# A change to a kernel

A Trainium2 kernel in raw Bass. Each change is traced through the code before it is run; then its result is given, and at the end why.

## The inputs

From the reference program:

~~~python
kernel_name = 'mk_gnn_preln_d4_gnn_r32_c58b31'
~~~

The reference program's inputs, by name, type and shape:

~~~text
x: float32 [50000, 128]
src: int32 [25000]
dst: int32 [25000]
edge_type_9: int32 [25000]
L0_gnn_W_msg: float32 [128, 128]
L0_gnn_b_msg: float32 [128]
L0_gnn_edge_embed: float32 [9, 128]
L0_gnn_W_ih: float32 [384, 128]
L0_gnn_W_hh: float32 [384, 128]
L0_gnn_b_ih: float32 [384]
L0_gnn_b_hh: float32 [384]
L1_gnn_W: float32 [128, 128]
L1_gnn_virtual_node: float32 [1, 128]
L2_gnn_coeffs_t: float32 [3]
L2_gnn_lin_weight: float32 [3, 128, 128]
L2_gnn_lin_bias: float32 [3, 128]
L2_gnn_att_src: float32 [3, 1, 4, 32]
L2_gnn_att_dst: float32 [3, 1, 4, 32]
L3_gnn_W1_l: float32 [128, 128]
L3_gnn_b1: float32 [128]
L3_gnn_W1_r: float32 [128, 128]
L3_gnn_W2_l: float32 [128, 128]
L3_gnn_b2: float32 [128]
L3_gnn_W2_r: float32 [128, 128]
~~~

## The kernel

This version passes the check below. Parts that the changes do not touch are left out, as marked.

~~~python
import concourse.bass as bass
from concourse import mybir
from concourse.alu_op_type import AluOpType as ALU
from contextlib import ExitStack
F32 = mybir.dt.float32
I32 = mybir.dt.int32
BF16 = mybir.dt.bfloat16
ACT = mybir.ActivationFunctionType
AX_X = mybir.AxisListType.X
P = 128
D = 128
NODES = 50000
EDGES = 25000
TILES = 400
NODES_PAD = P * TILES
REAL_P = NODES // TILES
GROUP = 4
GROUPS = TILES // GROUP
COLS = -(-EDGES // P)
EDGES_PAD = P * COLS
RING = 14
# ... lines 22 to 24 left out
WIDE = 144
SLOTS = WIDE - D
SPLIT = 3
STACK = 2 * SPLIT * SLOTS
HEADS = 4
HD = D // HEADS
XT_W = D + 2 * HEADS
# ... lines 32 to 41 left out
def due(value):
    return not isinstance(value, int) or value > 0
# ... lines 44 to 53 left out
    def sb(self, name, shape, dt=F32):
        return self.stack.enter_context(self.nc.sbuf_tensor(name, shape, dt))
# ... lines 56 to 62 left out
        self.stack.push(lambda kind, *_: self.clear() if kind is None else None)
        return self.stack.enter_context(self.nc.Block())
    def clear(self):
        with self.nc.Block() as block:
            @block.gpsimd
            def _(pool):
                for s in self.sems:
                    pool.sem_clear(s)
def stepper(eng, sem):
    count = [0]
    def step(ins):
        count[0] += 1
        ins.then_inc(sem, 1)
        eng.wait_ge(sem, count[0])
    return step
def earlier(K, **added):
    at = dict(K["counts"])
    for name, count in added.items():
        K["counts"][name] += count
    return at
def rows_by_group(table, width):
    return table.rearrange("(p j) d -> p (j d)", p=P)
def setup(nc, A, K):
    with ExitStack() as st:
        c = Ctx(nc, st)
        cur = c.sb("cur", [P, COLS]); prv = c.sb("prv", [P, COLS]); nxt = c.sb("nxt", [P, COLS])
        cur_i = c.sb("cur_i", [P, COLS], I32); prv_i = c.sb("prv_i", [P, COLS], I32)
        nxt_i = c.sb("nxt_i", [P, COLS], I32); typ_i = c.sb("typ_i", [P, COLS], I32)
        typ = c.sb("typ", [P, COLS]); is_end = c.sb("is_end", [P, COLS]); tmp = c.sb("tmp", [P, COLS])
        iota = c.sb("iota16", [P, 16]); tri = c.sb("tri", [P, P]); tri_t = c.sb("tri_t", [P, P])
        cur_bc = c.sb("cur_bc", [P, 2, P]); small = c.sb("small", [P, 8])
        lw = c.sb("lw", [P, 3, D]); lwt = c.sb("lwt", [P, 3, D]); w2 = c.sb("w2", [P, D])
# ... lines 95 to 101 stand in the diff
        pt = c.ps("pt", [P, 512]); pu = c.ps("pu", [P, 512]); pk = c.ps("pk", [P, 8])
        pw = c.ps("pw", [P, 512]); pe_ = c.ps("pe", [P, 512])
        head = c.sb("head_cols", [P, COLS]); one = c.sb("one_cols", [P, COLS]); count = c.sb("edge_count", [P, COLS])
        deg = c.sb("edge_deg", [P, COLS]); spare = c.sb("spare_rows", [P, COLS])
        s_ld = c.sem("setup_loaded"); s_z = c.sem("zero_ready"); s_cm = c.sem("carry_mask_ready")
        s_cc = c.sem("carry_count_ready"); s_v = c.sem("setup_vector"); s_pe = c.sem("setup_tensor"); s_bc = c.sem("setup_ready")
        s_em = c.sem("setup_emb_ready"); s_gw = c.sem("setup_gru_weights")
        block = c.phase()
        loads = [
            (cur_i, A["dst"][1:1 + EDGES_PAD].rearrange("(p c) -> p c", p=P)),
            (prv_i, A["dst"][0:EDGES_PAD].rearrange("(p c) -> p c", p=P)),
            (nxt_i, A["dst"][2:2 + EDGES_PAD].rearrange("(p c) -> p c", p=P)),
            (K["src_idx"], A["src"].rearrange("(p c) -> p c", p=P)),
            (typ_i, A["etype"].rearrange("(p c) -> p c", p=P)),
# ... lines 116 to 122 stand in the diff
            (spare, A["spare"]),
        ]
        @block.sync
        def _(sp):
            for t, src in loads:
                sp.dma_start(t[:], src).then_inc(s_ld, 16)
            sp.wait_ge(s_z, 1)
            for k in range(TILES * WIDE // CLEAR):
                sp.dma_start(rows_by_group(K["ag_wide"], WIDE)[:, k * CLEAR:(k + 1) * CLEAR],
                             K["zero"][:]).then_inc(K["wide_cleared"], 16)
        @block.vector
        def _(v):
            step = stepper(v, s_v)
            v.memset(K["zero"][:], 0.0).then_inc(s_z, 1)
            step(v.memset(K["ones"][:], 1.0))
            step(v.memset(K["eps"][:], EPS))
            step(v.memset(one[:], 1.0))
            v.wait_ge(s_ld, 16 * len(loads))
            for f, i in ((cur, cur_i), (prv, prv_i), (nxt, nxt_i), (typ, typ_i)):
                step(v.tensor_copy(f[:], i[:]))
            step(v.tensor_tensor(K["same"][:], prv[:], cur[:], ALU.is_equal))
            step(v.tensor_tensor(tmp[:], nxt[:], cur[:], ALU.is_equal))
            step(v.tensor_scalar(is_end[:], tmp[:], -1.0, 1.0, ALU.mult, ALU.add))
            step(v.tensor_scalar(tmp[:], cur[:], -SKIP, None, ALU.add))
            step(v.tensor_tensor(tmp[:], tmp[:], is_end[:], ALU.mult))
            step(v.tensor_scalar(K["dst_idx"][:], tmp[:], SKIP, None, ALU.add))
            step(v.tensor_copy(K["dst_row"][:], cur_i[:]))
            step(v.tensor_scalar(head[:], cur[:], cur[:, 0:1], K["same"][:, 0:1], ALU.is_equal, ALU.mult))
            step(v.tensor_tensor(K["head_end"][:], head[:], is_end[:], ALU.mult))
            step(v.tensor_reduce(small[:, 1:2], K["head_end"][:], AX_X, ALU.max))
            step(v.tensor_tensor(is_end[:], is_end[:], K["valid"][:], ALU.mult))
            step(v.tensor_tensor(cur[:], cur[:], spare[:], ALU.subtract))
            step(v.tensor_tensor(tmp[:], cur[:], is_end[:], ALU.mult))
            step(v.tensor_tensor(K["add_idx"][:], tmp[:], spare[:], ALU.add))
            step(v.tensor_tensor(is_end[:], is_end[:], K["head_end"][:], ALU.subtract))
            step(v.tensor_scalar(is_end[:], is_end[:], 0.0, None, ALU.max))
            step(v.tensor_tensor(tmp[:], cur[:], is_end[:], ALU.mult))
            step(v.tensor_tensor(K["add_idx_whole"][:], tmp[:], spare[:], ALU.add))
            step(v.tensor_tensor(small[:, 7:8], small[:, 1:2], K["valid"][:, 0:1], ALU.mult))
            step(v.tensor_tensor(small[:, 7:8], small[:, 7:8], cur[:, 0:1], ALU.mult))
            step(v.tensor_tensor(K["head_add_idx"][:], small[:, 7:8], spare[:, 0:1], ALU.add))
            step(v.tensor_tensor(cur[:], cur[:], spare[:], ALU.add))
            step(v.tensor_tensor_scan(count[:], K["same"][:], one[:], 0.0, ALU.mult, ALU.add))
            step(v.tensor_scalar(small[:, 2:3], cur[:, 0:1], -SKIP, None, ALU.add))
            step(v.tensor_tensor(small[:, 3:4], small[:, 1:2], small[:, 2:3], ALU.mult))
            step(v.tensor_scalar(K["head_idx"][:], small[:, 3:4], SKIP, None, ALU.add))
            step(v.tensor_scalar(typ[:], typ[:], 0.0, float(TYPES - 1), ALU.max, ALU.min))
            step(v.tensor_tensor(K["onehot"][:], typ[:].unsqueeze(2).to_broadcast([P, COLS, 16]),
                                 iota[:].unsqueeze(1).to_broadcast([P, COLS, 16]), ALU.is_equal))
            step(v.tensor_copy(cur_bc[:, 0, :], cur[:, 0:1].to_broadcast([P, P])))
            step(v.tensor_copy(cur_bc[:, 1, :], cur[:, COLS - 1:COLS].to_broadcast([P, P])))
            for o, w in ((w2[:], lw), (K["w_cat"][:, 0:D], lwt), (acol[:], cols)):
                step(v.tensor_scalar(o, w[:, 0, :], coef[:, 0:1], None, ALU.mult))
                for b in (1, 2):
                    step(v.scalar_tensor_tensor(o, w[:, b, :], coef[:, b:b + 1], o, ALU.mult, ALU.add))
            step(v.tensor_copy(ab[:, 0:D], K["ident"][:]))
            step(v.tensor_scalar(ab[:, D:D + HEADS], blk[:], acol[:, 0:1], None, ALU.mult))
            step(v.tensor_scalar(ab[:, D + HEADS:XT_W], blk[:], acol[:, 1:2], None, ALU.mult))
            step(v.tensor_copy(bias_bc[:], acol[:, 2:3].to_broadcast([P, P])))
            v.tensor_scalar(emb[:], emb[:], bm[:, 0:1], None, ALU.add).then_inc(s_em, 1)
            step(v.tensor_tensor(K["b_rz"][:], bb[:, 0, 0:2], bb[:, 1, 0:2], ALU.add))
            step(v.tensor_copy(K["b_n"][:], bb[:, :, 2]))
            v.tensor_copy(small[:, 4:5], small[:, 3:4]).then_inc(s_bc, 1)
            v.wait_ge(s_pe, 1)
            step(v.scalar_tensor_tensor(K["carry_qp"][:], pt[:, 0:P], cur[:, COLS - 1:COLS], tri[:],
                                        ALU.is_equal, ALU.mult))
            v.tensor_copy(small[:, 5:6], count[:, COLS - 1:COLS]).then_inc(s_cm, 1)
# ... lines 190 to 208 stand in the diff
            step(v.reciprocal(K["inv_edge"][:], deg[:]))
            step(v.tensor_tensor(tmp[:], K["inv_edge"][:], K["head_end"][:], ALU.mult))
            step(v.tensor_reduce(K["inv_head"][:], tmp[:], AX_X, ALU.max))
        @block.tensor
        def _(pe):
            pe.wait_ge(s_bc, 1)
            pe.transpose(pt[:, 0:P], cur_bc[:, 0, :], K["ident"][:])
            pe.transpose(pt[:, P:2 * P], cur_bc[:, 1, :], K["ident"][:])
            pe.matmul(pu[:, 0:2 * HEADS], w2[:], ab[:, D:XT_W], start=True, stop=True)
            pe.matmul(pu[:, 2 * HEADS:2 * HEADS + XT_W], bias_bc[:], ab[:],
                      start=True, stop=True).then_inc(s_pe, 1)
            pe.wait_ge(s_em, 1)
            pe.matmul(pw[:, 0:3 * D], w_msg[:], w_ih[:], start=True, stop=True)
            pe.matmul(pe_[0:STACK, 0:3 * D], emb[:], w_ih[:], start=True, stop=True).then_inc(s_gw, 1)
            pe.wait_ge(s_cm, 1)
            pe.matmul(pk[:, 0:1], K["carry_qp"][:], small[:, 5:6], start=True, stop=True).then_inc(s_cc, 1)
def edge_pass(nc, K, tag, table, sums, width, norm, node_stream=None, mean=False, into=False):
    onehot = width > D
    at = earlier(K, gathered=16 * STEPS, scattered=16 * STEPS, fix_rows=0 if into else 16, fix_written=16)
    g0, sc0 = at["gathered"], at["scattered"]
    with ExitStack() as st:
        c = Ctx(nc, st)
        n = lambda s: f"{tag}_{s}"
        gi = c.sb(n("gather_idx"), [P, RING], I32)
        si = c.sb(n("scatter_idx"), [P, RING], I32)
        g = c.sb(n("rows"), [P, RING, D])
        h = c.sb(n("norm_rows"), [P, RING, D]) if norm else g
        run = c.sb(n("run"), [P, RING, width])
        res = c.sb(n("mean"), [P, RING, width]) if mean else run
        s_res = c.sem(n("mean_done")) if mean else None
        s_hot = c.sem(n("counts_done")) if onehot else None
        bs = c.sb(n("bn"), [P, RING, 6]); mv = c.sb(n("mean_var"), [P, RING, 2])
        sd = c.sb(n("std"), [P, RING]); rs = c.sb(n("rstd"), [P, RING]); nm = c.sb(n("shift"), [P, RING])
        fix = c.sb(n("fix"), [P, width]); fixed = c.sb(n("fixed"), [P, width])
        carry = c.ps(n("carry"), [P, width])
# ... lines 244 to 252 left out
        if stream:
            PER = 7
            REST = GROUPS - STEPS * PER
# ... lines 256 to 270 left out
        if stream:
            @block.sync
            def _(sp):
                rows = rows_by_group(table, D)
                def load(i, m):
# ... lines 276 to 281 left out
                    sp.dma_start(nx[:, m, :], rows[:, bass.ds(q * (GROUP * D), GROUP * D)]).then_inc(s_nx[m], 16)
# ... lines 283 to 363 left out
        def _(v):
# ... lines 365 to 384 left out
            def body(i):
                for half in (0, 1):
# ... lines 387 to 407 left out
                    for k in range(a, a + HALF):
# ... lines 409 to 421 left out
                        if onehot:
                            if due(col):
                                v.wait_ge(s_hot, col)
                            v.scalar_tensor_tensor(run[:, k, D:width], prev[:, D:width], same,
# ... lines 426 to 442 left out
            if node_stream == "colsum":
                v.wait_ge(s_np, GROUPS)
# ... lines 445 to 456 left out
        if norm:
            @block.scalar
            def _(act):
                reg = act.alloc_register(n("act_count"))
                def node_group(i, m):
# ... lines 462 to 465 left out
                    act.copy(nr[:, m, :], K["node_rn"][:, bass.ds(q * (2 * GROUP), 2 * GROUP)]).then_inc(s_nr, 1)
                    act.wait_ge(s_nx[m], i * 16 + 16)
                    act.wait_ge(s_nr, q + 1)
                    for j in range(GROUP):
                        ins = act.activation(nh[:, m, j * D:(j + 1) * D], nx[:, m, j * D:(j + 1) * D], ACT.Relu,
                                             bias=nr[:, m, 2 * j + 1:2 * j + 2], scale=nr[:, m, 2 * j:2 * j + 1])
                        ins.then_inc(s_nh, 1)
                def body(i):
                    for half in (0, 1):
# ... lines 475 to 479 left out
                        act.activation(sd[:, a:a + HALF], mv[:, a:a + HALF, 1], ACT.Sqrt,
                                       bias=K["eps"][:, 0:1]).then_inc(s_sd, 1)
# ... lines 482 to 485 left out
                        for k in range(a, a + HALF):
# ... lines 487 to 490 left out
                            act.activation(h[:, k, :], g[:, k, :], ACT.Relu, bias=nm[:, k:k + 1],
# ... lines 492 to 522 left out
def finish_stats(nc, K, tag):
    with ExitStack() as st:
# ... lines 525 to 531 left out
        def _(act):
            act.activation(sd[:], mv[:, :, 1], ACT.Sqrt, bias=K["eps"][:, 0:1]).then_inc(s_sd, 1)
# ... lines 534 to 539 left out
def gru_nodes(nc, K, x_in, x_out):
    with ExitStack() as st:
# ... lines 542 to 545 left out
        aT = c.sb("gru_aT", [P, 2, GROUP * D]); cT = c.sb("gru_cT", [STACK, 2, GROUP * D], BF16)
        cb = c.sb("gru_counts", [P, 2, GROUP, STACK], BF16); ident_b = c.sb("gru_ident", [P, P], BF16)
# ... lines 548 to 554 left out
        pC = c.ps("gru_pC", [STACK, GROUP * D], BF16)
# ... lines 556 to 574 left out
        def _(sp):
# ... lines 576 to 595 left out
            looped(sp, body, GROUPS // GROUP)
            for q in range(GROUPS - 3, GROUPS):
                store(q, q % GROUP)
            for k in range(GROUP):
                sp.wait_ge(s_o[k], 16 * (GROUPS // GROUP))
            sp.wait_ge(s_clr, 16 * GROUPS)
        @block.gpsimd
        def _(pool):
# ... lines 604 to 621 left out
            def mix(q, b):
                pool.wait_ge(s_n, q + 1)
                pool.tensor_tensor(d[:, b, :], hT[:, b, :], nn[:, b, :], ALU.subtract).then_inc(s_d, 1)
# ... lines 625 to 635 left out
            looped(pool, body, GROUPS // GROUP)
            mix(GROUPS - 2, 0)
            mix(GROUPS - 1, 1)
        @block.scalar
        def _(act):
            def gates(q, b):
                act.wait_ge(s_gr, q + 1)
                act.activation(r[:, b, :], pR[:], ACT.Sigmoid, bias=K["b_rz"][:, 0:1]).then_inc(s_r, 1)
# ... lines 644 to 646 left out
                act.activation(nn[:, b, :], u[:, b, :], ACT.Tanh, bias=K["b_n"][:, 0:1]).then_inc(s_n, 1)
# ... lines 648 to 650 left out
                act.activation(z[:, b, :], pZ[:], ACT.Sigmoid, bias=K["b_rz"][:, 1:2]).then_inc(s_z, 1)
            def copies(q, b):
# ... lines 653 to 655 left out
                act.activation(aT[:, b, :], pB[:], ACT.Identity).then_inc(s_aT, 1)
# ... lines 657 to 666 left out
            looped(act, body, GROUPS // GROUP)
            gates(GROUPS - 1, 1)
        @block.vector
        def _(v):
# ... lines 671 to 673 left out
            def split(i, q, k):
                counts = ag[:, k, :, D:WIDE].unsqueeze(2).to_broadcast([P, GROUP, SPLIT, SLOTS])
                high, low = (cb[:, k % 2, :, a:a + STACK // 2].rearrange("p j (n t) -> p j n t", t=SLOTS)
                             for a in (0, STACK // 2))
# ... lines 678 to 682 left out
                v.tensor_tensor(low, counts, high, ALU.subtract).then_inc(s_lo, 1)
# ... lines 684 to 693 left out
            def add(i, q, k, stored):
                v.wait_ge(s_to, q + 1)
                if due(stored):
                    v.wait_ge(s_o[k], stored)
# ... lines 698 to 734 left out
            looped(v, body, GROUPS // GROUP, peel=2)
            new(GROUPS - 2, 0)
            add(0, GROUPS - 2, GROUP - 2, (GROUPS // GROUP - 1) * 16)
            n_input(GROUPS - 1, 1)
            stats(GROUPS - 2, GROUP - 2)
            new(GROUPS - 1, 1)
            add(0, GROUPS - 1, GROUP - 1, (GROUPS // GROUP - 1) * 16)
            stats(GROUPS - 1, GROUP - 1)
        @block.tensor
        def _(pe):
# ... lines 745 to 766 left out
            def gates(q, b, more=True):
# ... lines 768 to 770 left out
                for p, g, parts, done, free in ((pR, 0, "hic", s_gr, s_r), (pH, 2, "h", s_gh, s_t),
# ... lines 772 to 774 left out
                    for part in parts:
                        w, rhs = {"h": (K["w_hh"], hT), "i": (K["w_in"], aT), "c": (K["emb_in"], cT)}[part]
                        ins = pe.matmul(p[:], w[:, g * D:(g + 1) * D], rhs[:, b, :],
                                        start=(part == parts[0]), stop=(part == parts[-1]))
# ... lines 779 to 799 left out
            looped(pe, body, GROUPS // GROUP)
            gates(GROUPS - 1, 1, more=False)
            back(GROUPS - 1, 1)
def gin_nodes(nc, K, x_in, x_out):
    with ExitStack() as st:
# ... lines 805 to 811 left out
        h2 = c.sb("gin_h2", [P, 2, W]); h2T = c.sb("gin_h2T", [P, 2, W])
        xt = c.sb("gin_xt", [P, GROUP, GROUP, XT_W]); ad = c.sb("gin_ad", [P, GROUP, GROUP, HEADS])
        pA = [c.ps(f"gin_pA{b}", [P, W]) for b in range(2)]; pB = [c.ps(f"gin_pB{b}", [P, W]) for b in range(2)]
        pC = [c.ps(f"gin_pC{b}", [P, W]) for b in range(2)]; pD = [c.ps(f"gin_pD{b}", [P, 2, XT_W]) for b in range(2)]
        s_x = [c.sem(f"gin_x_in{k}") for k in range(GROUP)]; s_a = [c.sem(f"gin_sum_in{k}") for k in range(GROUP)]
        s_o = [c.sem(f"gin_x_out{k}") for k in range(GROUP)]; s_xs = [c.sem(f"gin_xt_out{k}") for k in range(GROUP)]
        s_as = [c.sem(f"gin_ad_out{k}") for k in range(GROUP)]
# ... lines 819 to 822 left out
        s_h2T = c.sem("gin_h2T_done"); s_md = c.sem("gin_xt_product"); s_xt = c.sem("gin_xt_done"); s_ad = c.sem("gin_ad_done")
        block = c.phase()
        xr, ar, xw = rows_by_group(x_in, D), rows_by_group(K["ag"], D), rows_by_group(x_out, D)
        xtw, adw = rows_by_group(K["xt"], XT_W), rows_by_group(K["ad"], HEADS)
        N = GROUPS // GROUP
        @block.sync
        def _(sp):
# ... lines 830 to 836 left out
            looped(sp, body, N)
            for k in range(GROUP):
                sp.wait_ge(s_o[k], 16 * N)
                sp.wait_ge(s_xs[k], 16 * N)
                sp.wait_ge(s_as[k], 16 * N)
        @block.gpsimd
        def _(pool):
# ... lines 844 to 861 left out
            def normalise_new(q, k):
                b = k % 2
                n1 = held(pool, reg, q + 1)
                pool.wait_ge(s_k, 1)
                pool.wait_ge(s_nm, n1)
                if due(q - 1):
                    n2 = held(pool, reg, q - 1)
                    pool.wait_ge(s_k, 1)
                    pool.wait_ge(s_tc, n2)
                for j in range(GROUP):
                    ins = pool.tensor_scalar(h2[:, b, j * D:(j + 1) * D], xo[:, k, j * D:(j + 1) * D],
                                             rs[:, b, j:j + 1], nm[:, b, j:j + 1], ALU.mult, ALU.add)
                ins.then_inc(s_h2, 1)
            def body(i):
                for k in range(GROUP):
                    q = i * GROUP + k
                    normalise(i, q, k)
                    if due(q - 1):
                        normalise_new(q - 2, (k - 2) % GROUP)
            looped(pool, body, N)
            normalise_new(GROUPS - 2, GROUP - 2)
            normalise_new(GROUPS - 1, GROUP - 1)
        @block.scalar
        def _(act):
            def turned(q, b):
                act.wait_ge(s_ta, q + 1)
                act.activation(tT[:, b, :], pA[b][:], ACT.Identity, bias=K["v_col"][:, 0:1]).then_inc(s_tT, 1)
            def deviation(q, b):
                act.wait_ge(s_mv, q + 1)
                if due(q - 1):
                    act.wait_ge(s_rs, q - 1)
                act.activation(sd[:, b, :], mv[:, b, :, 1], ACT.Sqrt, bias=K["eps"][:, 0:1]).then_inc(s_sd, 1)
# ... lines 894 to 899 stand in the diff
            def store_xt(q, k):
                act.wait_ge(s_ad, q + 1)
                act.dma_start(xtw[:, bass.ds(q * (GROUP * XT_W), GROUP * XT_W)].rearrange("p (j w) -> p j w", w=XT_W),
                             xt[:, k, :, :]).then_inc(s_xs[k], 16)
                act.dma_start(adw[:, bass.ds(q * (GROUP * HEADS), GROUP * HEADS)].rearrange("p (j w) -> p j w", w=HEADS),
                             ad[:, k, :, :]).then_inc(s_as[k], 16)
            def body(i):
                for k in range(GROUP):
                    q = i * GROUP + k
                    turned(q, k % 2)
                    if due(q):
# ... lines 911 to 924 stand in the diff
                store_xt(q, q % GROUP)
        @block.vector
        def _(v):
            reg = v.alloc_register("gin_vector")
            v.memset(sd[:], 1.0).then_inc(s_k, 1)
            def add_sums(i, q, k):
                v.wait_ge(s_hn, q + 1)
                v.wait_ge(s_a[k], i * 16 + 16)
                if due(q - 1):
                    v.wait_ge(s_ta, q - 1)
                v.scalar_tensor_tensor(tr[:, k % 2, :], hn[:, k % 2, :], 0.0, ag[:, k, :], ALU.max, ALU.add).then_inc(s_tr, 1)
            def add(q, k, stored):
                v.wait_ge(s_mb, q + 1)
                if due(stored):
                    v.wait_ge(s_o[k], stored)
                if due(q - 3):
                    v.wait_ge(s_h2, q - 3)
                v.scalar_tensor_tensor(xo[:, k, :], pB[k % 2][:], 0.0, x[:, k, :], ALU.max, ALU.add).then_inc(s_xo, 1)
            def stats(q, k):
                b = k % 2
                v.wait_ge(s_xo, q + 1)
                for j in range(GROUP):
                    ins = v.bn_stats(bs[:, b, j, :], xo[:, k, j * D:(j + 1) * D])
                ins.then_inc(s_bn, 1)
                if due(q - 1):
                    v.wait_ge(s_nm, q - 1)
                count = held(v, reg, q + 1)
                v.wait_ge(s_k, 1)
                v.wait_ge(s_bn, count)
                v.bn_aggr(mv[:, b, 0, :], bs[:, b, 0, :])
                for j in range(1, GROUP):
                    ins = v.bn_aggr(mv[:, b, j, :], bs[:, b, j, :])
                ins.then_inc(s_mv, 1)
            def scale(q, b):
                v.wait_ge(s_sd, q + 1)
                if due(q - 1):
                    v.wait_ge(s_h2, q - 1)
# ... lines 962 to 977 stand in the diff
                    add_sums(i, q, k)
# ... lines 979 to 986 stand in the diff
            last = GROUPS - 1
# ... lines 988 to 995 stand in the diff
            def turn(q, b):
                pe.wait_ge(s_tr, q + 1)
                if due(q - 1):
                    pe.wait_ge(s_tT, q - 1)
                for j in range(GROUP):
                    ins = pe.transpose(pA[b][:, j * D:(j + 1) * D], tr[:, b, j * D:(j + 1) * D], ident[:])
                ins.then_inc(s_ta, 1)
            def product(q, b):
                pe.wait_ge(s_tT, q + 1)
                if due(q - 1):
                    pe.wait_ge(s_xo, q - 1)
                for j in range(GROUP):
                    ins = pe.matmul(pB[b][:, j * D:(j + 1) * D], tT[:, b, j * D:(j + 1) * D], K["w1"][:],
                                    start=True, stop=True)
                ins.then_inc(s_mb, 1)
            def turn_new(q, b):
                pe.wait_ge(s_h2, q + 1)
                if due(q - 1):
                    pe.wait_ge(s_h2T, q - 1)
                for j in range(GROUP):
                    ins = pe.transpose(pC[b][:, j * D:(j + 1) * D], h2[:, b, j * D:(j + 1) * D], ident[:])
                ins.then_inc(s_tc, 1)
            def transform(q, b):
                pe.wait_ge(s_h2T, q + 1)
# ... lines 1020 to 1027 stand in the diff
                    q = i * GROUP + k
                    turn(q, k % 2)
                    if due(q - 2):
                        turn_new(q - 3, (k - 3) % 2)
                    product(q, k % 2)
                    if due(q - 2):
                        transform(q - 3, (k - 3) % 2)
            looped(pe, body, N)
            for q in range(GROUPS - 3, GROUPS):
                turn_new(q, q % 2)
                transform(q, q % 2)
def gat_gather(nc, K, G):
    at = earlier(K, gathered=16 * STEPS, scattered=16 * STEPS)
    g0, sc0 = at["gathered"], at["scattered"]
    with ExitStack() as st:
        c = Ctx(nc, st)
        gi = c.sb("gat_src", [P, RING], I32); di = c.sb("gat_dst", [P, RING], I32)
        g = c.sb("gat_rows", [P, RING, XT_W]); a = c.sb("gat_alpha", [P, RING, HEADS])
        s_start = c.sem("gat_start"); s_gi = c.sem("gat_src_ready"); s_di = c.sem("gat_dst_ready")
        s_g = K["gather_sems"]; s_a = K["scatter_sems"]
        s_cp = c.sem("gat_row_kept"); s_al = c.sem("gat_alpha_kept")
        block = c.phase()
        @block.gpsimd
        def _(pool):
            reg = pool.alloc_register("gat_pool")
            pool.memset(a[:], 0.0).then_inc(s_start, 1)
            pool.wait_ge(s_start, 1)
            def body(i):
                for k in range(RING):
                    if k % HALF == 0:
                        if due(i):
                            for kk in range(k, k + HALF):
# ... lines 1060 to 1073 left out
                    pool.indirect_dma_start(g[:, k, :], None, K["xt"], bass.IndirectOffsetOnAxis(gi[:, k:k + 1], 0),
                                            bounds_check=NODES_PAD - 1, oob_is_err=False).then_inc(s_g[k], 16)
                    pool.indirect_dma_start(a[:, k, :], None, K["ad"], bass.IndirectOffsetOnAxis(di[:, k:k + 1], 0),
# ... lines 1077 to 1079 left out
        def _(act):
            def body(i):
                for k in range(RING):
                    act.wait_ge(s_start, 1)
                    act.wait_ge(s_g[k], g0 + i * 16 + 16)
                    act.copy(G["rows"][:, bass.ds(i * RING + k, 1), :].rearrange("p a w -> p (a w)"),
# ... lines 1086 to 1096 left out
def gat_weights(nc, K, G):
    with ExitStack() as st:
# ... lines 1099 to 1104 left out
        def _(v):
# ... lines 1106 to 1111 left out
            step(v.tensor_tensor(d[:, 1:COLS, :], top[:, 0:COLS - 1, :], top[:, 1:COLS, :], ALU.subtract))
            step(v.tensor_scalar(d[:], d[:], 0.0, None, ALU.min))
            step(v.tensor_tensor(w[:], al[:], top[:], ALU.subtract))
            v.tensor_copy(pen[:, 0:1], pen[:, 1:2]).then_inc(s_d, 1)
            v.wait_ge(s_e, 2)
            step(v.tensor_tensor(rescale[:], rescale[:], K["same"][:].unsqueeze(2).to_broadcast([P, COLS, HEADS]), ALU.mult))
            for h in range(HEADS):
                step(v.tensor_tensor_scan(al[:, :, h], rescale[:, :, h], w[:, :, h], 0.0, ALU.mult, ALU.add))
            for o, src in ((G["head_den"], al), (G["head_top"], top)):
                step(v.tensor_tensor(d[:], src[:], K["head_end"][:].unsqueeze(2).to_broadcast([P, COLS, HEADS]), ALU.mult))
# ... lines 1122 to 1131 left out
def gat_sum(nc, K, G, x):
    at = earlier(K, scattered=16 * STEPS, fix_written=16)
    sc0 = at["scattered"]
    with ExitStack() as st:
# ... lines 1136 to 1154 left out
        def spread(col):
            return col.unsqueeze(2).to_broadcast([P, HEADS, HD])
# ... lines 1157 to 1193 left out
        def _(v):
# ... lines 1195 to 1197 left out
            def body(i):
                if due(i):
                    v.wait_ge(s_run, i * RING)
                rows = G["rows"][:, bass.ds(i * RING, RING), 0:D].rearrange("p c (h e) -> p c h e", h=HEADS)
                w = G["weight"][:, bass.ds(i * RING, RING), :].unsqueeze(3).to_broadcast([P, RING, HEADS, HD])
                v.tensor_tensor(wr[:].rearrange("p c (h e) -> p c h e", h=HEADS), rows, w, ALU.mult).then_inc(s_w, 1)
# ... lines 1204 to 1229 left out
            v.tensor_copy(tb[:], G["tail_top"][:].unsqueeze(2).to_broadcast([P, HEADS, P])).then_inc(s_tb, 1)
            step(v.tensor_scalar(pen[:], K["carry_pq"][:], -1.0, FAR, ALU.add, ALU.mult))
            v.wait_ge(s_pt, 1)
            step(v.tensor_tensor(cm[:], pt[:], pen[:].unsqueeze(1).to_broadcast([P, HEADS, P]), ALU.add))
            step(v.tensor_reduce(mt[:], cm[:], AX_X, ALU.max))
            step(v.tensor_tensor(mt[:], mt[:], G["head_top"][:], ALU.max))
            v.tensor_copy(mb[:], mt[:].unsqueeze(2).to_broadcast([P, HEADS, P])).then_inc(s_mb, 1)
            step(v.tensor_tensor(hs[:], G["head_top"][:], mt[:], ALU.subtract))
            v.wait_ge(s_pm, 1)
            for h in range(HEADS):
                ins = v.tensor_scalar(dd[:, h, :], pm[:, h, :], G["tail_top"][:, h:h + 1], 0.0, ALU.subtract, ALU.max)
            ins.then_inc(s_dd, 1)
            v.wait_ge(s_ex, 2)
            v.tensor_tensor(ge[:], ge[:], K["carry_qp"][:].unsqueeze(1).to_broadcast([P, HEADS, P]), ALU.mult).then_inc(s_ge, 1)
# ... lines 1244 to 1267 left out
def sage_first(nc, K, x_in, u_out, y_out):
    with ExitStack() as st:
# ... lines 1270 to 1281 left out
        s_aT = c.sem("s1_aT_done"); s_mc = c.sem("s1_product"); s_hA = c.sem("s1_h1_done"); s_md = c.sem("s1_product2")
# ... lines 1283 to 1286 left out
        N = GROUPS // GROUP
        @block.sync
        def _(sp):
# ... lines 1290 to 1304 left out
            looped(sp, body, N)
            for q in range(GROUPS - 3, GROUPS):
                store(q, q % GROUP)
            for k in range(GROUP):
                sp.wait_ge(s_uo[k], 16 * N)
                sp.wait_ge(s_yo[k], 16 * N)
        @block.gpsimd
        def _(pool):
            reg = pool.alloc_register("s1_pool")
            def body(i):
                for k in range(GROUP):
# ... lines 1316 to 1334 left out
                    pool.tensor_tensor(xb[:, k, :].rearrange("p (j d) -> p j d", d=D),
                                       x[:, k, :].rearrange("p (j d) -> p j d", d=D),
                                       K["b2_bc"][:].unsqueeze(1).to_broadcast([P, GROUP, D]), ALU.add).then_inc(s_xb, 1)
            looped(pool, body, N)
        @block.scalar
        def _(act):
            def body(i):
                for k in range(GROUP):
# ... lines 1343 to 1348 left out
                    act.activation(hA[:, k % 2, :], pC[:], ACT.Relu, bias=K["b1"][:, 0:1]).then_inc(s_hA, 1)
            def copy_u(q, k, stored):
                act.wait_ge(s_md, q + 1)
                if due(stored):
                    act.wait_ge(s_uo[k], stored)
                act.activation(uo[:, k, :], pU[k % 2][:], ACT.Identity).then_inc(s_u, 1)
            looped(act, body, N, peel=2)
            copy_u(GROUPS - 1, GROUP - 1, (N - 1) * 16)
        @block.vector
        def _(v):
            v.memset(aT[:], 0.0).then_inc(s_k, 1)
            v.wait_ge(s_k, 1)
            def add(q, k, stored):
                v.wait_ge(s_md, q + 1)
                v.wait_ge(s_xb, q + 1)
                if due(stored):
                    v.wait_ge(s_yo[k], stored)
# ... lines 1366 to 1373 left out
            looped(v, body, N, peel=2)
            add(GROUPS - 1, GROUP - 1, (N - 1) * 16)
        @block.tensor
        def _(pe):
            def second(q, k):
# ... lines 1379 to 1386 left out
                ins.then_inc(s_md, 1)
            def body(i):
                for k in range(GROUP):
                    q = i * GROUP + k
                    b = k % 2
                    pe.wait_ge(s_hn, q + 1)
                    if due(q):
                        pe.wait_ge(s_hT, q)
                    for j in range(GROUP):
                        ins = pe.transpose(pA[:, j * D:(j + 1) * D], hn[:, b, j * D:(j + 1) * D], K["ident"][:])
                    ins.then_inc(s_ta, 1)
                    pe.wait_ge(s_a[k], i * 16 + 16)
                    if due(q):
                        pe.wait_ge(s_aT, q)
                    for j in range(GROUP):
                        ins = pe.transpose(pB[:, j * D:(j + 1) * D], ag[:, k, j * D:(j + 1) * D], K["ident"][:])
                    ins.then_inc(s_tb, 1)
                    if due(q):
                        second(q - 1, k - 1)
                    pe.wait_ge(s_hT, q + 1)
                    pe.matmul(pC[:], K["w1r"][:], hT[:, b, :], start=True, stop=False)
                    pe.wait_ge(s_aT, q + 1)
                    pe.matmul(pC[:], K["w1l"][:], aT[:, b, :], start=False, stop=True).then_inc(s_mc, 1)
            looped(pe, body, N)
            second(GROUPS - 1, GROUP - 1)
def program(nc, A, out):
    with ExitStack() as st:
        c = Ctx(nc, st)
        K = {"counts": dict(gathered=0, scattered=0, fix_rows=0, fix_written=0)}
        for name, shape in (("ident", [P, P]), ("ones", [P, 1]), ("eps", [P, 1]), ("real", [P, 1]), ("valid", [P, COLS]),
                            ("same", [P, COLS]), ("carry_qp", [P, P]), ("carry_pq", [P, P]),
                            ("node_mv", [P, 2 * TILES]), ("node_rn", [P, 2 * TILES]), ("inv_edge", [P, COLS]), ("inv_head", [P, 1]),
# ... lines 1419 to 1428 stand in the diff
        K["scatter_sems"] = [c.sem(f"scattered{k}") for k in range(RING)]
        K["fix_sems"] = [c.sem("fix_rows"), c.sem("fix_written")]
        K["head_idx"] = c.sb("head_idx", [P, 1], I32); K["head_add_idx"] = c.sb("head_add_idx", [P, 1], I32)
        def dram(name, width):
            return nc.dram_tensor(name, [NODES_PAD, width], F32, kind="Internal").ap()
        K["ag_wide"], K["ag"] = dram("sums_wide", WIDE), dram("sums", D)
        K["xt"], K["ad"] = dram("gat_rows_t", XT_W), dram("gat_alpha_t", HEADS)
        x1, x2, u = (dram(n, D) for n in ("x1", "x2", "u_rows"))
        K["wide_cleared"] = c.sem("wide_cleared")
        with ExitStack() as s0:
            K["onehot"] = s0.enter_context(nc.sbuf_tensor("onehot", [P, COLS, 16], F32))
            K["zero"] = s0.enter_context(nc.sbuf_tensor("zero", [P, CLEAR], F32))
            setup(nc, A, K)
            edge_pass(nc, K, "e0", A["x"], K["ag_wide"], WIDE, True, "stats")
        finish_stats(nc, K, "f0")
        gru_nodes(nc, K, A["x"], x1)
        finish_stats(nc, K, "f1")
        edge_pass(nc, K, "e1", x1, K["ag"], D, True, "colsum")
        gin_nodes(nc, K, x1, x2)
        with ExitStack() as s2:
            G = {"rows": s2.enter_context(nc.sbuf_tensor("edge_rows", [P, COLS, XT_W], F32))}
            for name in ("alpha", "top", "rescale", "weight"):
                G[name] = s2.enter_context(nc.sbuf_tensor("edge_" + name, [P, COLS, HEADS], F32))
            for name in ("head_den", "head_top", "tail_den", "tail_top"):
                G[name] = s2.enter_context(nc.sbuf_tensor(name, [P, HEADS], F32))
            gat_gather(nc, K, G)
            gat_weights(nc, K, G)
            gat_sum(nc, K, G, x2)
        edge_pass(nc, K, "e3", x2, K["ag"], D, True, "stats", mean=True)
        finish_stats(nc, K, "f3")
        sage_first(nc, K, x2, u, out)
        edge_pass(nc, K, "e4", u, out, D, False, mean=True, into=True)
def kernel(**inputs):
    import numpy as np
    import concourse.bacc as bacc
    from concourse.bass_utils import run_bass_kernel_spmd as run
    a = {k: np.asarray(v) for k, v in inputs.items()}
    pad_e = EDGES_PAD - EDGES
    q = np.arange(P)
    e = np.arange(EDGES_PAD)
    def by_partition(v, parts):
        return np.ascontiguousarray(v.reshape(parts, D).T)
    arrays = {
        "x": np.pad(a["x"], ((0, NODES_PAD - NODES), (0, 0))),
        "src": np.pad(a["src"], (0, pad_e)),
        "dst": np.concatenate([np.array([-1], np.int32), a["dst"], np.full(pad_e, PAD_DST, np.int32),
                               np.array([-1], np.int32)]),
        "etype": np.pad(a["edge_type_9"], (0, pad_e)),
        "ident": np.eye(P, dtype=np.float32),
        "iota": np.tile(np.arange(16, dtype=np.float32), (P, 1)),
        "tri": (q[:, None] < q[None, :]).astype(np.float32),
        "tri_t": (q[:, None] > q[None, :]).astype(np.float32),
        "real": (q < NODES // TILES).astype(np.float32)[:, None],
        "valid": (e < EDGES).astype(np.float32).reshape(P, COLS),
        "spare": (NODES + (e % COLS % HALF) * P + e // COLS).astype(np.float32).reshape(P, COLS),
# ... lines 1484 to 1489 stand in the diff
        "w1": a["L1_gnn_W"], "vn": a["L1_gnn_virtual_node"].T,
        "coef": a["L2_gnn_coeffs_t"],
        "lin_w": a["L2_gnn_lin_weight"].transpose(1, 0, 2), "lin_wt": a["L2_gnn_lin_weight"].transpose(2, 0, 1),
        "att_cols": np.stack([a["L2_gnn_att_src"].reshape(3, D).T, a["L2_gnn_att_dst"].reshape(3, D).T,
                              a["L2_gnn_lin_bias"].reshape(3, D).T], 2).transpose(0, 1, 2),
        "w1l": a["L3_gnn_W1_l"].T, "w1r": a["L3_gnn_W1_r"].T,
        "w2lr": np.concatenate([a["L3_gnn_W2_l"].T, a["L3_gnn_W2_r"].T], 1),
        "b1": a["L3_gnn_b1"][:, None], "b2": a["L3_gnn_b2"],
    }
    arrays = {"in_" + k: np.ascontiguousarray(v) for k, v in arrays.items()}
    nc = bacc.Bacc("TRN2", target_bir_lowering=False, num_devices=1)
    A = {k[3:]: nc.dram_tensor(k, v.shape, mybir.dt.from_np(v.dtype), kind="ExternalInput").ap()
         for k, v in arrays.items()}
    out = nc.dram_tensor("out_rows", [NODES_PAD, D], F32, kind="ExternalOutput").ap()
    program(nc, A, out)
    r = run(nc, [arrays], core_ids=[0])
    return r.results[0]["out_rows"][:NODES]
~~~

## The check

Each version is built for the chip and then run in the instruction-level simulator with its race detector on. The run must end, and the outputs must be finite and agree with the reference within bounds. A version can fail by a data race, a semaphore race, a deadlock, NaN or inf, wrong values, a read of memory that it has not written, or a refusal by the build. The simulator fills memory that was never written with NaN and refuses most reads of bytes that still belong to an earlier tile.

## Change 1, to the kernel above

~~~diff
--- before.py
+++ after.py
@@ -95,7 +95,7 @@
         coef = c.sb("coef", [P, 3]); cols = c.sb("att_cols", [P, 3, 3]); acol = c.sb("acol", [P, 3])
         blk = c.sb("blk", [P, HEADS]); ab = c.sb("ab", [P, XT_W]); bias_bc = c.sb("bias_bc", [P, P])
         bm = c.sb("bm", [P, 1]); emb = c.sb("emb_cols", [P, STACK]); w_msg = c.sb("w_msg", [P, D])
-        w_ih = c.sb("w_ih", [P, 3 * D]); part = c.sb("part_mask", [STACK, SPLIT])
+        w_ih = c.sb("w_ih", [P, 3 * D]); part = c.sb("part_mask", [STACK, SPLIT]); pick = c.sb("pick_rows", [STACK, P])
         part_b = c.sb("emb_part", [STACK, 3 * D], BF16); part_f = c.sb("emb_part_f", [STACK, 3 * D])
         rest = c.sb("emb_rest", [STACK, 3 * D]); chosen = c.sb("emb_chosen", [STACK, 3 * D])
         bb = c.sb("bb", [P, 2, 3])
@@ -116,7 +116,7 @@
             (iota, A["iota"]), (tri, A["tri"]), (tri_t, A["tri_t"]), (K["ident"], A["ident"]),
             (lw, A["lin_w"]), (lwt, A["lin_wt"]), (coef, A["coef"].partition_broadcast(P)),
             (cols, A["att_cols"]), (blk, A["blk"]), (bm, A["b_msg"]),
-            (emb, A["emb"]), (w_msg, A["w_msg"]), (w_ih, A["w_ih"]), (part, A["part"]), (K["w_hh"], A["w_hh"]),
+            (emb, A["emb"]), (w_msg, A["w_msg"]), (w_ih, A["w_ih"]), (part, A["part"]), (pick, A["pick"]), (K["w_hh"], A["w_hh"]),
             (bb, A["b_gru"]), (K["w1"], A["w1"]), (K["vn"], A["vn"]), (K["w1l"], A["w1l"]),
             (K["w1r"], A["w1r"]), (K["w2lr"], A["w2lr"]), (K["b1"], A["b1"]),
             (K["b2_bc"], A["b2"].partition_broadcast(P)), (K["real"], A["real"]), (K["valid"], A["valid"]),
@@ -190,19 +190,23 @@
             step(v.scalar_tensor_tensor(K["carry_pq"][:], pt[:, P:2 * P], cur[:, 0:1], tri_t[:],
                                         ALU.is_equal, ALU.mult))
             step(v.tensor_copy(K["w_cat"][:, D:XT_W], pu[:, 0:2 * HEADS]))
-            step(v.tensor_copy(K["xt_bias"][:], pu[:, 2 * HEADS:2 * HEADS + XT_W]))
             v.wait_ge(s_gw, 1)
             step(v.tensor_copy(K["w_in"][:], pw[:, 0:3 * D]))
-            step(v.tensor_copy(rest[:], pe_[0:STACK, 0:3 * D]))
-            for n in range(SPLIT):
-                step(v.tensor_copy(part_b[:], rest[:]))
-                step(v.tensor_copy(part_f[:], part_b[:]))
-                if n == 0:
-                    step(v.tensor_scalar(chosen[:], part_f[:], part[:, 0:1], None, ALU.mult))
-                else:
-                    step(v.scalar_tensor_tensor(chosen[:], part_f[:], part[:, n:n + 1], chosen[:], ALU.mult, ALU.add))
-                step(v.tensor_tensor(rest[:], rest[:], part_f[:], ALU.subtract))
-            step(v.tensor_copy(K["emb_in"][:], chosen[:]))
+            def parts(out, values, width):
+                step(v.tensor_copy(rest[:, 0:width], values))
+                for n in range(SPLIT):
+                    step(v.tensor_copy(part_b[:, 0:width], rest[:, 0:width]))
+                    step(v.tensor_copy(part_f[:, 0:width], part_b[:, 0:width]))
+                    if n == 0:
+                        step(v.tensor_scalar(chosen[:, 0:width], part_f[:, 0:width], part[:, 0:1], None, ALU.mult))
+                    else:
+                        step(v.scalar_tensor_tensor(chosen[:, 0:width], part_f[:, 0:width], part[:, n:n + 1],
+                                                    chosen[:, 0:width], ALU.mult, ALU.add))
+                    step(v.tensor_tensor(rest[:, 0:width], rest[:, 0:width], part_f[:, 0:width], ALU.subtract))
+                step(v.tensor_copy(out, chosen[:, 0:width]))
+            parts(K["emb_in"][:], pe_[0:STACK, 0:3 * D], 3 * D)
+            parts(K["xt_bias"][:], pu[0:STACK, 2 * HEADS:2 * HEADS + XT_W], XT_W)
+            step(v.tensor_copy(K["one_row"][:], pick[:]))
             v.wait_ge(s_cc, 1)
             step(v.tensor_copy(small[:, 6:7], pk[:, 0:1]))
             step(v.scalar_tensor_tensor(deg[:], head[:], small[:, 6:7], count[:], ALU.mult, ALU.add))
@@ -894,6 +898,15 @@
             def turned_new(q, b):
                 act.wait_ge(s_tc, q + 1)
                 act.activation(h2T[:, b, :], pC[b][:], ACT.Relu).then_inc(s_h2T, 1)
+            def rows(q, k, stored):
+                act.wait_ge(s_md, q + 1)
+                if due(stored):
+                    act.wait_ge(s_xs[k], stored)
+                    act.wait_ge(s_as[k], stored)
+                act.activation(xt[:, k, 0:2, :], pD[0][:], ACT.Identity)
+                act.activation(xt[:, k, 2:4, :], pD[1][:], ACT.Identity).then_inc(s_xt, 1)
+                act.wait_ge(s_xt, q + 1)
+                act.copy(ad[:, k, :, :], xt[:, k, :, D + HEADS:XT_W]).then_inc(s_ad, 1)
             def store_x(q, k):
                 act.wait_ge(s_xo, q + 1)
                 act.dma_start(xw[:, bass.ds(q * W, W)], xo[:, k, :]).then_inc(s_o[k], 16)
@@ -911,14 +924,18 @@
                         deviation(q - 1, (k - 1) % 2)
                     if due(q - 2):
                         turned_new(q - 3, (k - 3) % 2)
+                    if due(q - 3):
+                        rows(q - 4, k, (i - 1) * 16)
                     if due(q - 1):
                         store_x(q - 2, (k - 2) % GROUP)
                     if due(q - 4):
                         store_xt(q - 5, (k - 5) % GROUP)
             looped(act, body, N, peel=2)
             deviation(GROUPS - 1, 1)
+            rows(GROUPS - 4, 0, (N - 1) * 16)
             for q in range(GROUPS - 3, GROUPS):
                 turned_new(q, q % 2)
+                rows(q, q % GROUP, (N - 1) * 16)
             for q in range(GROUPS - 2, GROUPS):
                 store_x(q, q % GROUP)
             for q in range(GROUPS - 5, GROUPS):
@@ -962,16 +979,6 @@
                 v.reciprocal(rs[:, b, :], sd[:, b, :]).then_inc(s_rs, 1)
                 v.wait_ge(s_rs, q + 1)
                 v.scalar_tensor_tensor(nm[:, b, :], mv[:, b, :, 0], -1.0, rs[:, b, :], ALU.mult, ALU.mult).then_inc(s_nm, 1)
-            def rows(q, k, stored):
-                v.wait_ge(s_md, q + 1)
-                if due(stored):
-                    v.wait_ge(s_xs[k], stored)
-                    v.wait_ge(s_as[k], stored)
-                bias = K["xt_bias"][:].unsqueeze(1).to_broadcast([P, 2, XT_W])
-                v.tensor_tensor(xt[:, k, 0:2, :], pD[0][:], bias, ALU.add)
-                v.tensor_tensor(xt[:, k, 2:4, :], pD[1][:], bias, ALU.add).then_inc(s_xt, 1)
-                v.wait_ge(s_xt, q + 1)
-                v.tensor_copy(ad[:, k, :, :], xt[:, k, :, D + HEADS:XT_W]).then_inc(s_ad, 1)
             def body(i):
                 for k in range(GROUP):
                     q = i * GROUP + k
@@ -979,8 +986,6 @@
                     if due(q):
                         add(q - 1, (k - 1) % GROUP, (i if k >= 1 else i - 1) * 16)
                         stats(q - 1, (k - 1) % GROUP)
-                    if due(q - 3):
-                        rows(q - 4, k, (i - 1) * 16)
                     if due(q):
                         scale(q - 1, (k - 1) % 2)
             looped(v, body, N, peel=2)
@@ -988,8 +993,6 @@
             add(last, GROUP - 1, (N - 1) * 16)
             stats(last, GROUP - 1)
             scale(last, 1)
-            for q in range(GROUPS - 4, GROUPS):
-                rows(q, q % GROUP, (N - 1) * 16)
         @block.tensor
         def _(pe):
             ident = K["ident"]
@@ -1020,8 +1023,10 @@
                 if due(q):
                     pe.wait_ge(s_xt, q)
                 for j in range(GROUP):
-                    ins = pe.matmul(pD[j // 2][:, j % 2, :], h2T[:, b, j * D:(j + 1) * D], K["w_cat"][:],
-                                    start=True, stop=True)
+                    pe.matmul(pD[j // 2][:, j % 2, :], h2T[:, b, j * D:(j + 1) * D], K["w_cat"][:],
+                              start=True, stop=False)
+                    ins = pe.matmul(pD[j // 2][:, j % 2, :], K["one_row"][:], K["xt_bias"][:],
+                                    start=False, stop=True)
                 ins.then_inc(s_md, 1)
             def body(i):
                 for k in range(GROUP):
@@ -1419,10 +1424,11 @@
                             ("head_end", [P, COLS]),
                             ("w_in", [P, 3 * D]), ("w_hh", [P, 3 * D]),
                             ("b_rz", [P, 2]), ("b_n", [P, 2]), ("w1", [P, D]), ("vn", [P, 1]), ("v_col", [P, 1]),
-                            ("w_cat", [P, XT_W]), ("xt_bias", [P, XT_W]), ("w1l", [P, D]), ("w1r", [P, D]),
+                            ("w_cat", [P, XT_W]), ("w1l", [P, D]), ("w1r", [P, D]),
                             ("w2lr", [P, 2 * D]), ("b1", [P, 1]), ("b2_bc", [P, D])):
             K[name] = c.sb(name, shape)
-        K["emb_in"] = c.sb("emb_in", [STACK, 3 * D], BF16)
+        for name, width in (("emb_in", 3 * D), ("xt_bias", XT_W), ("one_row", P)):
+            K[name] = c.sb(name, [STACK, width], BF16)
         for name in ("src_idx", "dst_idx", "add_idx", "add_idx_whole", "dst_row"):
             K[name] = c.sb(name, [P, COLS], I32)
         K["gather_sems"] = [c.sem(f"gathered{k}") for k in range(RING)]
@@ -1484,6 +1490,8 @@
         "blk": (q[:, None] // HD == np.arange(HEADS)[None, :]).astype(np.float32),
         "emb": np.tile(np.pad(a["L0_gnn_edge_embed"].T, ((0, 0), (0, SLOTS - TYPES))), (1, 2 * SPLIT)),
         "part": (np.arange(STACK)[:, None] // SLOTS % SPLIT == np.arange(SPLIT)[None, :]).astype(np.float32),
+        "pick": np.repeat((np.arange(STACK)[:, None] % SLOTS == 0) & (np.arange(STACK)[:, None] < STACK // 2),
+                          P, 1).astype(np.float32),
         "b_msg": a["L0_gnn_b_msg"][:, None],
         "w_msg": a["L0_gnn_W_msg"], "w_ih": a["L0_gnn_W_ih"].T, "w_hh": a["L0_gnn_W_hh"].T,
         "b_gru": np.stack([by_partition(a["L0_gnn_b_ih"], 3), by_partition(a["L0_gnn_b_hh"], 3)], 1),
~~~

### Trace

1. The hunks, in order.
- Setup buffers: adds `pick` [96, P].
- Setup loads: adds `(pick, A["pick"])`.
- Setup vector: `parts()` now builds both `K["emb_in"]` and `K["xt_bias"]`, using `rest`, `part_b`, `part_f`, `chosen`; `K["one_row"]` is copied from `pick`.
- GIN scalar: adds `rows`, which touches `pD`, `xt`, `ad`, `s_md`, `s_xs`, `s_as`, `s_xt`, `s_ad`.
- GIN scalar body and tail: call `rows`.
- GIN vector: `rows` and its calls go, tail included.
- GIN tensor: each j now has two matmuls into `pD[j // 2]`.
- Program: `xt_bias` and `one_row` become bf16 [96, ...].
- Host: `pick` array.

2. Constants. SLOTS = 144 - 128 = 16, STACK = 2*3*16 = 96, XT_W = 128 + 8 = 136, GROUPS = 400/4 = 100, N = 25. The last group is q = 99 in slot 3.

3. Is the new bias product numerically right? `bias_bc` repeats `acol[:, 2:3]` over its columns, so every row of `pu[:, 8:144]` holds the same bias. `part` row r selects piece r//16 % 3. Rows 0, 16 and 32 therefore hold the first, second and third bf16 pieces. `pick` is 1 exactly where r % 16 == 0 and r < 48, which is those rows. `one_row.T @ xt_bias` sums the three pieces once for each of the 128 output rows. Three 8-bit mantissa pieces cover fp32 closely. The values hold.

4. Are the setup scratch buffers reused safely? `rest`, `part_b`, `part_f` and `chosen` are 384 wide, and the second call uses 136. Each instruction goes through `step`, which increments `s_v` and waits for it before the next. Multiplication at n == 0 writes `chosen` before anything reads it. `pu` is complete because `v.wait_ge(s_pe, 1)` stands earlier. `pick` is counted by `16 * len(loads)`, which grows with the list. Host shape is [96, 128], matching the tile. Closed.

5. Operands and accumulation in `transform`. `h2T` and `w_cat` are fp32 with 128 rows; `one_row` and `xt_bias` are bf16 with 96 rows at partition 0. Each instruction has two operands of one dtype, and both outputs are fp32 [128, 136]. A `pD` tile is 2*136*4 = 1088 bytes, inside a bank. Could j = 1's start=True spoil j = 0? The Trainium skill on PSUM says `first_mm` clears the bits of the whole bank but not the data. The j = 0 pair has received both its products before j = 1 begins, and it takes no further add. The second matmul of j = 1 finds its own bits set and adds. Closed.

6. Does the PE reuse of `pD` still have its guard? `pe.wait_ge(s_xt, q)` precedes transform(q). `s_xt` now comes from the second scalar activation of group q-1. The skill calls ScalarE a strict FIFO queue, and the first activation precedes the second on it. The same increment precedes `act.copy(ad...)` through `act.wait_ge(s_xt, q + 1)`. Store waits for `s_ad`. The readers of `pD` are thus ordered with its next writes.

7. Steady-state progress, scalar against tensor. Take q = 50 in the body (i = 12, k = 2). Scalar runs turned(50), deviation(49), turned_new(47), rows(46), store_x(48), store_xt(45). rows(46) needs `s_md` >= 47, from transform(46) in PE iteration 49. That transform needs h2T(46), produced by scalar iteration 49, and `s_xt` >= 46, from rows(45) in scalar iteration 49. product(49) before it needs turned(49), also in scalar iteration 49, and `s_xo` >= 48, from vector add(47) in vector iteration 48. No cycle there.

8. First trips. At q = 4, due(1) holds, so rows(0, 0, 0) runs; stored is 0 and no store wait is made. store_xt(0) runs at q = 5, after rows(0). Correct order.

9. Does the body's slot wait find its store already issued? rows(q-4, k, (i-1)*16) needs the previous use of slot k, group q-8. At q = 8 (i = 2) it asks for 16, from store_xt(0), issued at q = 5. At q = 50 it asks for 176 = 11 stores in slot 2 (groups 2, 6, ..., 42); group 42 is issued at q = 47. At q = 99 (i = 24) rows(95) asks for 368 = 23 stores in slot 3 (3, ..., 91); group 91 is issued at q = 96. The body closes.

10. Now the tail, where stores and `rows` share one queue. The body's last trip, q = 99, issues store_xt(94). Then come deviation(99), rows(96, 0, 384), then turned_new and rows for 97, 98, 99, then `store_x`, and only then `for q in range(GROUPS - 5, GROUPS):` with `store_xt(q, q % GROUP)`, that is groups 95 to 99.
- rows(96), slot 0: 384 = 24 stores (0, ..., 92), group 92 issued at q = 97. Passes.
- rows(97), slot 1: last needed is group 93, issued at q = 98. Passes.
- rows(98), slot 2: last needed is group 94, issued at q = 99. Passes.
- rows(99), slot 3: last needed is group 95. Its store_xt(95) belongs to a body trip q = 100 that does not exist, so it stands in the tail after rows(99).

11. Can anything else raise `s_xs[3]` to 384? `store_xt` is the only printed incrementer, and its calls are all on the scalar queue. Before rows(99), slot 3 has stores 3, 7, ..., 91, which is 23, hence 368. `due(384)` is true, so `act.wait_ge(s_xs[3], 384)` is executed and never met. `s_as[3]` is short in the same way. Previously `rows` sat on the vector queue, so the scalar queue could go on to store_xt(95) while vector waited. Moving it removed that independence. Sync's final `sp.wait_ge(s_xs[k], 16 * N)` also hangs.

12. The forecast weighs this. Bias pieces, accumulation and scratch reuse all close, and growth in SBUF is a few hundred bytes per partition. The tail wait of rows(99) on a store queued behind it is a self-wait of the scalar queue on every schedule. A deadlock is expected in `gin_nodes`.

Verdict before the run: it deadlocks (chance of passing: 3 in 100).

### Result

The version deadlocked.

~~~text
DeadlockException: Deadlock detected!
simulate(): machine quiescent with 5 timeline(s) still parked — deadlock:
  Core 0: ACT waits for an instruction of its own.
  The program has branches, so an instruction said to be still to come may never run.
  Core 0: ACT is stuck at I-6283 (EventSemaphore, just before kernel.py:906): gin_xt_out3 (Sem253) is 368 and must be >= 384. ACT I-6293 (DMACopy, kernel.py:915) would add 16, but comes 6 instructions after this wait, on the same engine; 1 more instruction would add to it.
  Core 0: PL is stuck at I-6900 (EventSemaphore, just before kernel.py:70): barrier_Pool_Activation_PE_DVE_SP_gather (Sem96) is 2 and must be >= 4. ACT I-6891 (Drain, just after kernel.py:917) would add 1, but comes 17 instructions after I-6283, where ACT is stuck; 61 more instructions would add to it.
  Core 0: PE is stuck at I-6894 (EventSemaphore, just after kernel.py:1028): barrier_Pool_Activation_PE_DVE_SP_release (Sem97) is 0 and must be >= 1. PL I-6901 (EventSemaphore, just before kernel.py:70) would add 4, but comes 1 instruction after I-6900, where PL is stuck; 15 more instructions would add to it.
  Core 0: DVE is stuck at I-6896 (EventSemaphore, just after kernel.py:981): barrier_Pool_Activation_PE_DVE_SP_release (Sem97) is 0 and must be >= 1. PL I-6901 (EventSemaphore, just before kernel.py:70) would add 4, but comes 1 instruction after I-6900, where PL is stuck; 15 more instructions would add to it.
  ... the rest is left out
~~~

## Trying a fix

Steps 10 and 11 found this fault: ACT is stuck at the `gin_xt_out3` wait of `rows(99)`, at 368 against 384, and its own DMACopy six instructions later, `store_xt(95)`, is what adds 16. That store has to be issued before `rows(99)`.

~~~diff
--- before.py
+++ after.py
@@ -933,4 +933,5 @@
             looped(act, body, N, peel=2)
             deviation(GROUPS - 1, 1)
+            store_xt(GROUPS - 5, GROUP - 1)
             rows(GROUPS - 4, 0, (N - 1) * 16)
             for q in range(GROUPS - 3, GROUPS):
@@ -939,5 +940,5 @@
             for q in range(GROUPS - 2, GROUPS):
                 store_x(q, q % GROUP)
-            for q in range(GROUPS - 5, GROUPS):
+            for q in range(GROUPS - 4, GROUPS):
                 store_xt(q, q % GROUP)
         @block.vector
~~~

`store_xt(95)` needs `s_ad` at 96, which `rows(95)` supplied in the last trip, so both slot 3 semaphores can reach 384 before `rows(99)`. The shortened loop stores 96 to 99, so every slot still reaches 400. No buffer is added. What remains is a fault that the deadlock hid, such as a late race report, or wrong values in the bias pieces. Neither shows in the printed lines. Chance of passing: 90 in 100.

The patched version passed the check.

The pass confirms that issuing `store_xt(95)` before `rows(96)` to `rows(99)` ends the deadlock, and no second fault showed; the patched version was not run on a chip. The patch cures the fault: each group is still stored once, and `rows` stays on the scalar queue. It gives up no part of the change. Between `rows(96)` and the loop that calls `rows` for 97 to 99 would be another place for that store.

## Why change 1 failed

The deciding rule comes from the code and the message: an engine cannot pass a wait whose increment it issues later itself. Before the change, `rows` waited on the vector queue, which left ACT free to reach the store. A chip would hang too: the hang-debugging page of the Trainium skill lists unsatisfiable semaphore waits as a cause.

The trace in hindsight. The forecast before the run of change 1 was right, and steps 10 and 11, which decided it, hold. Slots 0, 1 and 2 have 24 stores each at their last wait in `rows`, from groups up to 92, 93 and 94, so only slot 3 falls short. The patched version leaves the bias split, the two-matmul accumulation and the reuse of setup scratch as they were, so its pass supports steps 3 to 6 in the simulator. The body of `looped` is left out; the count in the message agrees with the trip count taken for it.

To carry over. When a block that waits for a slot's store moves onto the queue that issues those stores, list that queue's order through the tail, and check for each slot that the store awaited is issued before the wait, since a lag that works in the loop body may be lost where the tail groups the stores last.
